# A change to a kernel

A Trainium2 kernel in raw Bass. Each change is traced through the code before it is run; then its result is given, and at the end why.

## The inputs

From the reference program:

~~~python
kernel_name = 'mk_prb_d1_jaxref_r4_e641d0'
_drawn_inputs = setup_inputs
def setup_inputs(seed: int=0):
    np.random.seed(seed)
    _w = jnp.asarray
    def _L0_attn_setup():
        import jax, jax.numpy as jnp
        import numpy as np
        B, S, H, NH = (1, 1024, 256, 16)
        DH = H // NH
        def _split_heads(x):
            b, s, h = x.shape
            return jnp.transpose(x.reshape(b, s, NH, DH), (0, 2, 1, 3))
        key = jax.random.key(seed)
        ks = jax.random.split(key, 9)
        sc = 0.02
        return {'queries': jax.random.normal(ks[0], (B, S, H), jnp.float32), 'keys': jax.random.normal(ks[1], (B, S, H), jnp.float32), 'values': jax.random.normal(ks[2], (B, S, H), jnp.float32), 'Wq_w': jax.random.normal(ks[3], (H, H), jnp.float32) * sc, 'Wq_b': jax.random.normal(ks[4], (H,), jnp.float32) * sc, 'Wk_w': jax.random.normal(ks[5], (H, H), jnp.float32) * sc, 'Wk_b': jax.random.normal(ks[6], (H,), jnp.float32) * sc, 'Wv_w': jax.random.normal(ks[7], (H, H), jnp.float32) * sc, 'Wv_b': jax.random.normal(ks[8], (H,), jnp.float32) * sc}
    _L0_attn_in = _L0_attn_setup()
    def _L0_ffn_setup():
        import jax, jax.numpy as jnp
        import numpy as np
        MAX_VAL = 100.0
        key = jax.random.key(seed)
        k1, k2, k3 = jax.random.split(key, 3)
        B, S, D_IN, D_OUT = (4, 2048, 256, 256)
        x = jax.random.normal(k1, (B, S, D_IN), dtype=jnp.float32)
        weights = jax.random.normal(k2, (D_OUT, D_IN), dtype=jnp.float32)
        scale = jnp.ones((D_OUT,), dtype=jnp.float32)
        bias = jax.random.normal(k3, (D_OUT,), dtype=jnp.float32)
        return {'x': x, 'weights': weights, 'scale': scale, 'bias': bias}
    _L0_ffn_in = _L0_ffn_setup()
    _d = {'L0_attn_queries': _L0_attn_in['queries'], 'L0_attn_keys': _L0_attn_in['keys'], 'L0_attn_values': _L0_attn_in['values'], 'L0_attn_Wq_w': _L0_attn_in['Wq_w'], 'L0_attn_Wq_b': _L0_attn_in['Wq_b'], 'L0_attn_Wk_w': _L0_attn_in['Wk_w'], 'L0_attn_Wk_b': _L0_attn_in['Wk_b'], 'L0_attn_Wv_w': _L0_attn_in['Wv_w'], 'L0_attn_Wv_b': _L0_attn_in['Wv_b'], 'L0_ffn_weights': _L0_ffn_in['weights'], 'L0_ffn_scale': _L0_ffn_in['scale'], 'L0_ffn_bias': _L0_ffn_in['bias']}
    _x0 = _d['L0_attn_queries']
    _d['L0_attn_queries'] = jax.random.normal(jax.random.fold_in(jax.random.key(seed), 1), (16, 1024, 256), dtype=_x0.dtype)
    del _x0
    return _d
def setup_inputs(seed=0):
    import zlib
    import numpy as np
    out = dict(_drawn_inputs(seed))
    spreads = {'L0_ffn_scale': (1.0, 0.2)}
    factors = {'L0_attn_keys': 8.0,
     'L0_attn_values': 8.0,
     'L0_attn_Wq_w': 8.0,
     'L0_attn_Wq_b': 8.0,
     'L0_attn_Wk_w': 8.0,
     'L0_attn_Wk_b': 55.889,
     'L0_attn_Wv_w': 8.0,
     'L0_attn_Wv_b': 64.0}
    for name, (base, spread) in spreads.items():
        noise = np.random.default_rng([zlib.crc32(name.encode()), seed]).standard_normal(out[name].shape)
        drawn = base * np.exp(spread * noise) if base else spread * noise
        out[name] = jnp.asarray(drawn.astype(out[name].dtype))
    for name, factor in factors.items():
        out[name] = (out[name] * factor).astype(out[name].dtype)
    return out
~~~

## The kernel

This version passes the check below. Parts that the changes do not touch are left out, as marked.

~~~python
from contextlib import ExitStack
import concourse.bass as bass
from concourse import mybir
FP32 = mybir.dt.float32
BF16 = mybir.dt.bfloat16
ALU = mybir.AluOpType
ACT = mybir.ActivationFunctionType
AX = mybir.AxisListType
def attention_block(nc: bass.Bass, x, keys_t, values_t, wq_t, bq, wk_t, bk, wv_t, bv, wf_t, scale, bias, out):
    P = 128
    NB, S, H = x.shape
    T = keys_t.shape[1]
    NH = 16
    DH = H // NH
    EPS = 1e-5
    LIMIT = 100.0
    BANK = 512
    IC = H // P
    HALF = NH // 2
    GROUP = 4
    J = H * 4 // S * 4
    NST = S // P
    NTH = T // BANK
    NTC = T // P
    NA = S // BANK
    TERMS = (0, 0, 1, 0, 2, 1)
    KTERMS = (0, 1, 0, 2, 0, 1)
    KS = len(TERMS) * DH
    KM = KS + 3
    QUADS = HALF // GROUP * NA * (NTC // 2)
    UNITS = QUADS * GROUP
    TILES = HALF * NST * NTH
    EXP_SCALE = float(DH) ** -0.5
    ctx = ExitStack()
    with ctx:
        def sb(name, shape, dt):
            return ctx.enter_context(nc.sbuf_tensor(name, shape, dt))
        def sem(name):
            return ctx.enter_context(nc.semaphore(name))
        recip_dram = nc.dram_tensor("recip", (HALF, S), FP32, kind="Internal").ap()
        kstack = sb("kstack", [KM, NH, T], BF16)
        qstack = [sb(f"qstack{i}", [KM, HALF, S], BF16) for i in range(2)]
        vones = sb("vones", [P, NTC, NH, DH, 2], FP32)
        probs = sb("probs", [P, 2 * GROUP, 2 * BANK], FP32)
        parts = sb("parts", [P, 3, 2, S], BF16)
        proj = sb("proj", [P, 2, BANK], FP32)
        mrows = proj[0:3 * HALF, 0, :].bitcast(BF16)
# ... lines 48 to 50 left out
        dense = sb("dense", [P, NA, 2, BANK], FP32)
        base_new = sb("base_new", [P, NA, J * H], FP32)
        base_cur = sb("base_cur", [P, NA, J * H], FP32)
        taken = sb("taken", [P, 2, BANK], FP32)
# ... lines 55 to 61 left out
        mx = sb("mx", [P, NST, HALF, NTH], FP32)
        mneg = sb("mneg", [P, NST, HALF], FP32)
        mrest = sb("mrest", [P, NST, HALF], FP32)
        mparts = sb("mparts", [P, NST, 3, HALF], BF16)
# ... lines 66 to 82 left out
        key_proj = [dense[:, a, :, :] for a in range(NTH)]
        base_bf = base_cur[:, :, :].bitcast(BF16)
        key_parts = [base_bf[:, 0, :].rearrange("p (o t) -> p o t", o=2),
                     base_bf[:, 1, :].rearrange("p (o t) -> p o t", o=2),
                     fin[:, 0, :].bitcast(BF16).rearrange("p (o t) -> p o t", o=2)]
# ... lines 88 to 91 left out
        score_ps = [ctx.enter_context(nc.psum_tensor(f"score_ps{i}", [P, 2 * BANK], FP32)) for i in range(2)]
        value_ps = ctx.enter_context(nc.psum_tensor("value_ps", [P, BANK], FP32))
        RING = 3
        ring = [ctx.enter_context(nc.psum_tensor(f"ring{i}", [P, BANK], FP32)) for i in range(RING)]
# ... lines 96 to 103 left out
        s_kc = sem("s_kc")
        s_ks = sem("s_ks")
# ... lines 106 to 122 left out
        s_qr = sem("s_qr")
        s_qc = sem("s_qc")
        s_split = sem("s_split")
        s_load = [[sem(f"s_load{i}{g}") for g in range(2)] for i in range(2)]
        s_f = sem("s_f")
        s_dense = sem("s_dense")
        s_base = sem("s_base")
        s_badd = sem("s_badd")
        s_bcopy = sem("s_bcopy")
        s_mm = sem("s_mm")
        s_mx = sem("s_mx")
        s_mc = sem("s_mc")
        s_ms = sem("s_ms")
        s_mT = sem("s_mT")
        s_mrow = sem("s_mrow")
        s_rows = [sem(f"s_rows{i}") for i in range(2)]
# ... lines 139 to 150 left out
        def wait(eng, s, value):
            if not (isinstance(value, int) and value <= 0):
                eng.wait_ge(s, value)
        def quad_of(q):
            return q // (NA * NTC // 2), q // (NTC // 2) % NA, q % (NTC // 2)
        def ring_order(jobs, first):
            return [(*job, (first + n) % RING) for n, job in enumerate(jobs)]
        AHEAD = [(kind, a, i) for a in range(NA) for kind in ("turn", "project", "dense") for i in range(2)]
        AHEAD_UNITS = [18 + i * 3 for i in range(len(AHEAD))]
        AHEAD_TIME = {"turn": 0.25, "project": 0.95, "dense": 1.1}
        LEAD = 12
        ROWS_UNIT = 60
        KEY_JOBS = ring_order([(n // 2, n % 2) for n in range(2 * NTH)], 0)
        SCALE_BANK = len(KEY_JOBS) % RING
        FIRST_JOBS = ring_order(AHEAD, len(KEY_JOBS) + 1)
        VALUE_JOBS = ring_order([(n,) for n in range(NTC // 2)], len(KEY_JOBS) + 1 + len(AHEAD))
        assert (len(KEY_JOBS) + 1 + len(VALUE_JOBS)) % RING == 0 and len(AHEAD) % RING == 0 and LEAD % RING == 0
        def ring_jobs(ahead):
            weight = [1.0] * UNITS
            if ahead:
                weight[:20] = [0.75] * 20
                for job, i in zip(AHEAD, AHEAD_UNITS):
                    weight[i] += AHEAD_TIME[job[0]]
            steps, n, order = [], LEAD, 0
            for i in range(UNITS):
                upto = LEAD + round(TILES * sum(weight[:i + 1]) / sum(weight))
                jobs = [("max", k, 0) for k in range(n, upto)]
                n = upto
                if ahead:
                    jobs += [job for job, at in zip(AHEAD, AHEAD_UNITS) if at == i]
                if i == ROWS_UNIT:
                    jobs.append(("rows", 0, 0))
                steps.append([(*job, (order + k) % RING) for k, job in enumerate(jobs)])
                order += len(jobs)
            assert n == TILES + LEAD and order % RING == 0
            return steps
        LAST_BANK = [next(i for i, jobs in enumerate(ring_jobs(ahead)) if ("max", TILES - 1) in [j[:2] for j in jobs])
                     for ahead in (False, True)]
        assert max(LAST_BANK) < ROWS_UNIT
        def place(b, hh, n):
            if n >= TILES:
                if hh == 1 and isinstance(b, int) and b == NB - 1:
                    return None
                b, hh, n = (b, 1, n - TILES) if hh == 0 else (b + 1, 0, n - TILES)
            return b, hh, n // (NST * NTH), n // NTH % NST, n % NTH
        def run(eng, half_step):
            half_step(0, 0, None, None, False)
            half_step(0, 1, (0, 0), None, True)
            with eng.Fori(1, NB - 1) as b:
                half_step(b, 0, (b - 1, 1), (b - 1, 0), False)
                half_step(b, 1, (b, 0), (b - 1, 1), True)
            half_step(NB - 1, 0, (NB - 2, 1), (NB - 2, 0), False)
            half_step(NB - 1, 1, (NB - 1, 0), (NB - 2, 1), False)
            half_step(None, None, (NB - 1, 1), (NB - 1, 0), False)
            half_step(None, None, None, (NB - 1, 1), False)
        block = ctx.enter_context(nc.Block())
        @block.sync
        def _(sp):
            def load_x(b):
                sp.dma_start(xin[:, :, :, :], x[b].rearrange("(a p j) c -> p a j c", p=P, j=J)).then_inc(s_xin, 16)
# ... lines 211 to 216 left out
            def pack_sums(b, hh):
                first, second = fixed((b * 4 + hh * 2 + 2) * 16), fixed((b * 4 + hh * 2 + 2) * 16)
                sp.wait_ge(s_gather[0], first)
                sp.wait_ge(s_gather[1], second)
                sp.dma_start(sums[:, :], fin[0:P:DH, 1, :]).then_inc(s_pack, 16)
# ... lines 222 to 226 left out
            def load_queries(b, hh, g):
                stack(qstack[hh], g * GROUP, [parts[:, k, hh, :] for k in range(3)], g, TERMS, s_load[hh][g])
            def gather(b, hh, a):
                before, now = fixed((b * 2 + hh) * 16), fixed(b * 8 + hh * 4 + a + 1)
                if a == 0:
                    wait(sp, s_out, before)
                sp.wait_ge(s_taken, now)
                g = a // NA
                sp.dma_start(fin[g * 64:(g + 1) * 64, :, (a % NA) * BANK:(a % NA + 1) * BANK],
                             taken[:, a % 2, :]).then_inc(s_gather[a % 2], 16)
# ... lines 237 to 255 left out
            load_queries(0, 0, 0)
            sp.wait_ge(s_kd, 4 * 16 * len(TERMS))
            def half_step(b, hh, att, last, ahead):
                if last:
                    gather(*last, 3)
                if b is not None:
                    load_queries(b, hh, 1)
                if last:
                    pack_sums(*last)
                if b is not None and hh == 0 and not (isinstance(b, int) and b == NB - 1):
                    sp.wait_ge(s_badd, b * 4 + 4)
                    load_x(b + 1)
                if last:
                    spread_reciprocals(*last)
                    fb, fh = last
                    result = out[fb].rearrange("(f p j) c -> f p (j c)", f=2, p=P)[fh]
                    sp.wait_ge(s_res, fb * 2 + fh + 1)
                    sp.dma_start(result, fin[:, 1, :]).then_inc(s_out, 16)
                if b is not None and hh == 1:
                    sp.wait_ge(s_badd, b * 4 + 4)
                    sp.dma_start(base_cur[:, :, :], base_new[:, :, :]).then_inc(s_bcopy, 16)
                if att:
                    gather(*att, 0)
                    gather(*att, 1)
                if b is not None and hh == 0:
                    load_queries(b, 1, 0)
                if ahead:
                    sp.wait_ge(s_split, b * NA + 2 * NA)
                    load_queries(b + 1, 0, 0)
                if att:
                    gather(*att, 2)
                if b is not None:
                    sp.wait_ge(s_mrow, b * 2 + hh + 1)
                    sp.dma_start(qstack[hh][KS:KM, :, :], mrows).then_inc(s_rows[hh], 16)
            run(sp, half_step)
            sp.wait_ge(s_out, NB * 2 * 16)
        @block.tensor
        def _(pe):
            users = []
            def bank(b, n, s, per, k, shift=0):
                if len(users) >= RING:
                    s0, per0, k0, shift0 = users[-RING]
                    pe.wait_ge(s0, (b + shift0) * per0 + k0)
                assert n == len(users) % RING
                users.append((s, per, k, shift))
                return ring[n]
            def scores(b, hh, u, c):
                g, a, tp = quad_of(u // GROUP)
                h = g * GROUP + u % GROUP
                if c == 0:
                    if u == 0:
                        if isinstance(b, int) and b == 0 and hh == 0:
                            pe.wait_ge(s_ones, 2)
                        pe.wait_ge(s_rows[hh], b * 16 + 16)
                    wait(pe, s_probs, b * 2 * UNITS + hh * UNITS + u - 1)
                tc = 2 * tp + c
                mm = pe.matmul(score_ps[u % 2][:, c * BANK:(c + 1) * BANK],
# ... lines 313 to 329 left out
            def maxima(b, hh, n, to):
                where = place(b, hh, n)
                if where is None:
                    assert to == len(users) % RING
                    users.append(users[-RING])
                    return
                nb, nh, h, st, th = where
                if n % (TILES // 2) == 0:
                    pe.wait_ge(s_load[nh][h // GROUP], nb * 16 * len(TERMS) + 16 * len(TERMS))
                ps = bank(b, to, s_mx, 2 * TILES, hh * TILES + n + 1)
                pe.matmul(ps[:, :], qstack[nh][0:KS, h, st * P:(st + 1) * P],
                          kstack[0:KS, nh * HALF + h, th * BANK:(th + 1) * BANK],
                          start=True, stop=True).then_inc(s_mm, 1)
            def turn_maxima(b, hh, to):
                ps = bank(b, to, s_mrow, 2, hh + 1)
                pe.wait_ge(s_ms, b * 2 + hh + 1)
                rows = ps[0:3 * HALF, :].bitcast(BF16)
                for st in range(NST):
                    mm = pe.transpose(rows[:, st * P:(st + 1) * P], mparts[:, st, :, :], identb[:, :])
                mm.then_inc(s_mT, 1)
# ... lines 350 to 393 left out
            for n, to in VALUE_JOBS:
# ... lines 395 to 402 left out
                mm.then_inc(s_vp, 1)
            pe.wait_ge(s_kd, 4 * 16 * len(TERMS))
            for n in range(LEAD):
                maxima(-1, 1, TILES + n, n % RING)
            def half_step(b, hh, att, last, ahead):
                if b is not None and hh == 0:
                    users[-RING:] = [(s, per, k, shift - 1) for s, per, k, shift in users[-RING:]]
                steps = ring_jobs(ahead)
                for i in range(UNITS):
                    q, u = i // GROUP, i % GROUP
                    jobs = steps[i] if b is not None else []
                    def ring_work(some):
                        for kind, a, k, to in some:
                            if kind == "max":
                                maxima(b, hh, a, to)
                            elif kind == "rows":
                                turn_maxima(b, hh, to)
                            else:
                                next_batch(b, kind, a, k, to)
                    if att:
                        scores(*att, i, 0)
                    ring_work(jobs[0:1])
                    if att:
                        scores(*att, i, 1)
                    ring_work(jobs[1:2])
                    if u % 2 and (last if q == 0 else att):
                        weigh(*(last if q == 0 else att), (q - 1) % QUADS, u // 2)
                    ring_work(jobs[2:])
            run(pe, half_step)
        @block.scalar
        def _(act):
            def exponentials(b, hh, u):
                q = u // GROUP
                if u % GROUP == 0:
                    wait(act, s_pv, b * 2 * QUADS + hh * QUADS + q - 1)
                act.wait_ge(s_scores, b * 2 * UNITS + hh * UNITS + u + 1)
                nc.scalar.activation(probs[:, q % 2 * GROUP + u % GROUP, :], score_ps[u % 2][:, :],
                                     ACT.Exp, scale=EXP_SCALE).then_inc(s_probs, 1)
            def take(b, hh, a):
                wait(act, s_gather[a % 2], (b * 4 + hh * 2 + a // 2) * 16)
                act.wait_ge(s_pv, b * 2 * QUADS + hh * QUADS + 4 * a + 4)
                nc.scalar.activation(taken[:, a % 2, :], value_ps[:, :], ACT.Copy).then_inc(s_taken, 1)
            def take_job(b, hh, ahead, kind, a, i, src):
                if kind == "turn":
                    if i == 0:
                        wait(act, s_f, (b + 1) * 4 + a * 2)
                    act.wait_ge(s_xT, (b + 1) * 4 + a * 2 + i + 1)
                    nc.scalar.activation(xnT[:, i, :], ring[src][:, :], ACT.Copy).then_inc(s_xTc, 1)
                if kind == "project":
                    if i == 0:
                        wait(act, s_split, (b + 1) * NA + a)
                        if a == 0:
                            wait(act, s_rows[0], (b + 1) * 16)
                            wait(act, s_rows[1], b * 16)
                    act.wait_ge(s_q, (b + 1) * 4 + a * 2 + i + 1)
                    nc.scalar.activation(proj[:, i, :], ring[src][:, :], ACT.Relu,
                                         bias=bq_sb[:, i:i + 1]).then_inc(s_qr, 1)
                if kind == "rows":
                    act.wait_ge(s_mT, b * 2 + hh + 1)
                    wait(act, s_split, (b + 2 if ahead else b + 1) * NA)
                    wait(act, s_rows[1 - hh], (b + hh) * 16)
                    nc.scalar.activation(mrows, ring[src][0:3 * HALF, :].bitcast(BF16),
                                         ACT.Copy).then_inc(s_mrow, 1)
            act.wait_ge(s_wk, 48)
            for n, (a, oc, src) in enumerate(KEY_JOBS):
                act.wait_ge(s_kp, n + 1)
                nc.scalar.activation(key_proj[a][:, oc, :], ring[src][:, :], ACT.Relu,
                                     bias=bk_sb[:, oc:oc + 1]).then_inc(s_kr, 1)
            act.wait_ge(s_wq, 32)
            for kind, a, i, src in FIRST_JOBS:
                take_job(-1, 1, True, kind, a, i, src)
            act.wait_ge(s_id, 6)
            for n, src in VALUE_JOBS:
                act.wait_ge(s_vp, n + 1)
                nc.scalar.activation(vones[:, 2 * n:2 * n + 2, :, :, 0],
                                     ring[src][:, :].rearrange("p (i h d) -> p i h d", i=2, d=DH),
                                     ACT.Relu).then_inc(s_vr, 1)
            def half_step(b, hh, att, last, ahead):
                steps = ring_jobs(ahead)
                for i in range(UNITS):
                    if att:
                        exponentials(*att, i)
                    if b is not None:
                        for kind, a, k, src in steps[i]:
                            take_job(b, hh, ahead, kind, a, k, src)
                    if last and i == GROUP - 1:
                        take(*last, 3)
                    if att and i % (4 * GROUP) == GROUP - 1 and i > GROUP:
                        take(*att, i // (4 * GROUP) - 1)
            run(act, half_step)
        @block.vector
        def _(dve):
            def reduce_bank(b, hh, n, src):
                where = place(b, hh, n)
                if where is None:
                    return
                h, st, th = where[2:]
                dve.wait_ge(s_mm, b * 2 * TILES + hh * TILES + n + 1)
                nc.vector.tensor_reduce(mx[:, st, h, th:th + 1], ring[src][:, :], AX.X, ALU.max).then_inc(s_mx, 1)
            def split_maxima(b, hh):
                step = b * 8 + hh * 4
                dve.wait_ge(s_mx, b * 2 * TILES + (hh + 1) * TILES)
                nc.vector.tensor_reduce(mneg[:, :, :], mx[:, :, :, :], AX.X, ALU.max, negate=True).then_inc(s_mc, 1)
                wait(dve, s_mT, b * 2 + hh)
                dve.wait_ge(s_mc, step + 1)
                nc.vector.tensor_copy(mparts[:, :, 0, :], mneg[:, :, :]).then_inc(s_mc, 1)
                dve.wait_ge(s_mc, step + 2)
                nc.vector.tensor_tensor(mrest[:, :, :], mneg[:, :, :], mparts[:, :, 0, :], ALU.subtract).then_inc(s_mc, 1)
                dve.wait_ge(s_mc, step + 3)
                nc.vector.tensor_copy(mparts[:, :, 1, :], mrest[:, :, :]).then_inc(s_mc, 1)
                dve.wait_ge(s_mc, step + 4)
                nc.vector.tensor_tensor(mparts[:, :, 2, :], mrest[:, :, :], mparts[:, :, 1, :],
                                        ALU.subtract).then_inc(s_ms, 1)
            def statistics(b, a, j):
                if (a, j) == (0, 0):
                    dve.wait_ge(s_xin, (b + 1) * 16 + 16)
                nc.vector.bn_stats(stats[:, a, j, :], xin[:, a, j, :]).then_inc(s_stats, 1)
            def aggregate(a, j):
                nc.vector.bn_aggr(meanvar[:, a, j, :], stats[:, a, j, :]).then_inc(s_mv, 1)
# ... lines 522 to 530 left out
            def clip(b, a, i, src):
                if a == 0 and i == 0:
                    wait(dve, s_badd, (b + 1) * 4)
                dve.wait_ge(s_f, (b + 1) * 4 + a * 2 + i + 1)
                nc.vector.tensor_scalar(dense[:, a, i, :], ring[src][:, :], LIMIT, -LIMIT,
                                        ALU.min, ALU.max).then_inc(s_dense, 1)
            def reciprocals(b, hh):
                dve.wait_ge(s_pack, (b * 2 + hh + 1) * 16)
                nc.vector.reciprocal(sums[:, :], sums[:, :]).then_inc(s_rec, 1)
            def split_keys(a):
                hi, mid, lo = (part[:, :, a * BANK:(a + 1) * BANK] for part in key_parts)
                rest = key_proj[a]
                dve.wait_ge(s_kr, 2 * a + 2)
                nc.vector.tensor_copy(hi, rest).then_inc(s_kc, 1)
                dve.wait_ge(s_kc, 3 * a + 1)
                nc.vector.tensor_tensor(rest, rest, hi, ALU.subtract).then_inc(s_kc, 1)
                dve.wait_ge(s_kc, 3 * a + 2)
                nc.vector.tensor_copy(mid, rest).then_inc(s_kc, 1)
                dve.wait_ge(s_kc, 3 * a + 3)
                nc.vector.tensor_tensor(lo, rest, mid, ALU.subtract).then_inc(s_ks, 1)
            nc.vector.memset(kstack[KS:KM, 0, :], 1.0).then_inc(s_ones, 1)
            ROW_TILES = [(a, j) for a in range(NA) for j in range(J)]
            for a, j in ROW_TILES:
# ... lines 554 to 580 left out
            for kind, a, i, src in FIRST_JOBS:
                if kind == "dense":
                    clip(-1, a, i, src)
            for n in range(LEAD):
                reduce_bank(-1, 1, TILES + n, n % RING)
            def half_step(b, hh, att, last, ahead):
                steps = ring_jobs(ahead)
                for i in range(UNITS):
                    q, u = i // GROUP, i % GROUP
                    if ahead and i < 8:
                        statistics(b, *ROW_TILES[i])
                    if ahead and i in (5, 9):
                        dve.wait_ge(s_stats, (b + 1) * 8 + i - 1)
                    if b is not None:
                        for kind, a, k, src in steps[i]:
                            if kind == "max":
                                reduce_bank(b, hh, a, src)
                                if a == TILES - 1:
                                    split_maxima(b, hh)
                            if kind == "dense":
                                clip(b, a, k, src)
                    if ahead and 5 <= i < 13:
                        aggregate(*ROW_TILES[i - 5])
                    if ahead and 12 <= i < 20:
                        normalise(b, *ROW_TILES[i - 12])
                    if last and q == 2 and u == 1:
                        reciprocals(*last)
            run(dve, half_step)
        @block.gpsimd
        def _(pool):
            def tt(dst, in0, in1, op):
                return nc.gpsimd.tensor_tensor(dst, in0, in1, op)
            def split(dst, src, one, s, before):
                tt(dst[0], src, one, ALU.mult).then_inc(s, 1)
                pool.wait_ge(s, before + 1)
                tt(src, src, dst[0], ALU.subtract).then_inc(s, 1)
                pool.wait_ge(s, before + 2)
                tt(dst[1], src, one, ALU.mult).then_inc(s, 1)
                pool.wait_ge(s, before + 3)
                return tt(dst[2], src, dst[1], ALU.subtract)
# ... lines 621 to 646 left out
            def split_queries(b, a):
                if a == 0:
                    for hh in range(2):
                        for g in range(2):
                            wait(pool, s_load[hh][g], (b + 1) * 16 * len(TERMS))
                pool.wait_ge(s_qr, (b + 1) * 4 + a * 2 + 2)
                split(parts_of(a), proj[:, :, :], ones_block, s_qc, (b + 1) * 6 + a * 3).then_inc(s_split, 1)
            def base(b):
                wait(pool, s_bcopy, (b + 1) * 16)
                for a in range(NA):
                    pool.wait_ge(s_xn, (b + 1) * NA + a + 1)
                    tt(base_new[:, a, :], xin[:, a, :, :].rearrange("p j c -> p (j c)"),
                       xn[:, a, :, :].rearrange("p j c -> p (j c)"), ALU.add).then_inc(s_base, 1)
                for a in range(NA):
                    for i in range(2):
                        if i == 0:
                            pool.wait_ge(s_base, (b + 1) * NA + a + 1)
                        pool.wait_ge(s_dense, (b + 1) * 4 + a * 2 + i + 1)
                        part = base_new[:, a, i * BANK:(i + 1) * BANK]
                        tt(part, part, dense[:, a, i, :], ALU.add).then_inc(s_badd, 1)
            def finish(b, hh):
                pool.wait_ge(s_spread, (b * 2 + hh + 1) * 16)
                tt(fin[:, 0, :], fin[:, 0, :], fin[:, 1, :], ALU.mult).then_inc(s_norm, 1)
                pool.wait_ge(s_norm, b * 2 + hh + 1)
                pool.wait_ge(s_bcopy, b * 16 + 16)
                tt(fin[:, 1, :].rearrange("p (a q j) -> p a q j", a=NA, j=J),
                   base_cur[:, hh, :].rearrange("p (a q j) -> p a q j", a=NA, j=J),
                   fin[:, 0, :].rearrange("p (a j q) -> p a q j", a=NA, j=J), ALU.add).then_inc(s_res, 1)
# ... lines 675 to 686 left out
            for a in range(NA):
                split_queries(-1, a)
            base(-1)
            pool.wait_ge(s_badd, 4)
            nc.gpsimd.memset(kstack[KS:KM, 1:, :], 1.0).then_inc(s_ones, 1)
            pool.wait_ge(s_ones, 2)
            def half_step(b, hh, att, last, ahead):
                if ahead:
                    root(b, 0)
                    root(b, 1)
                if last:
                    finish(*last)
                if ahead:
                    split_queries(b, 0)
                    split_queries(b, 1)
                    base(b)
            run(pool, half_step)
def kernel(**inputs):
# ... lines 705 to 707 left out
    def head_order(a):
        return a.reshape(4, 4, 16, *a.shape[1:]).swapaxes(1, 2).reshape(a.shape)
# ... lines 710 to 726 left out
    args = [nc.dram_tensor(k, v.shape, mybir.dt.from_np(v.dtype), kind="ExternalInput").ap() for k, v in arrays.items()]
    out = nc.dram_tensor("out", g["attn_queries"].shape, FP32, kind="ExternalOutput").ap()
# ... lines 729 to 731 left out
~~~

## The check

Each version is built for the chip and then run in the instruction-level simulator with its race detector on. The run must end, and the outputs must be finite and agree with the reference within bounds. A version can fail by a data race, a semaphore race, a deadlock, NaN or inf, wrong values, a read of memory that it has not written, or a refusal by the build. The simulator fills memory that was never written with NaN and refuses most reads of bytes that still belong to an earlier tile.

## Change 1, to the kernel above

~~~diff
--- before.py
+++ after.py
@@ -30,6 +30,7 @@
     QUADS = HALF // GROUP * NA * (NTC // 2)
     UNITS = QUADS * GROUP
     TILES = HALF * NST * NTH
+    PART = GROUP * NST * NTH
     EXP_SCALE = float(DH) ** -0.5
     ctx = ExitStack()
     with ctx:
@@ -44,11 +45,11 @@
         probs = sb("probs", [P, 2 * GROUP, 2 * BANK], FP32)
         parts = sb("parts", [P, 3, 2, S], BF16)
         proj = sb("proj", [P, 2, BANK], FP32)
-        mrows = proj[0:3 * HALF, 0, :].bitcast(BF16)
+        mrows = sb("mrows", [3 * GROUP, S], BF16)
         xin = sb("xin", [P, NA, J, H], FP32)
         xn = sb("xn", [P, NA, J, H], FP32)
         xnT = sb("xnT", [P, IC, BANK], FP32)
-        dense = sb("dense", [P, NA, 2, BANK], FP32)
+        dense = sb("dense", [P, 2, BANK], FP32)
         base_new = sb("base_new", [P, NA, J * H], FP32)
         base_cur = sb("base_cur", [P, NA, J * H], FP32)
         taken = sb("taken", [P, 2, BANK], FP32)
@@ -60,9 +61,9 @@
         ident = sb("ident", [P, P], FP32)
         identb = sb("identb", [P, P], BF16)
         mx = sb("mx", [P, NST, HALF, NTH], FP32)
-        mneg = sb("mneg", [P, NST, HALF], FP32)
-        mrest = sb("mrest", [P, NST, HALF], FP32)
-        mparts = sb("mparts", [P, NST, 3, HALF], BF16)
+        mneg = sb("mneg", [P, NST, GROUP], FP32)
+        mrest = sb("mrest", [P, NST, GROUP], FP32)
+        mparts = sb("mparts", [P, NST, 3, GROUP], BF16)
         stats = sb("stats", [P, NA, J, 6], FP32)
         meanvar = sb("meanvar", [P, NA, J, 2], FP32)
         rstd = sb("rstd", [P, NA, J], FP32)
@@ -80,7 +81,7 @@
         wv_sb = probs[:, 4, BANK:2 * BANK].rearrange("p (c o) -> p c o", c=IC)
         wft_sb = probs[:, 5, 0:BANK].rearrange("p (c o) -> p c o", c=IC)
         sign_sb = probs[:, 5, BANK:2 * BANK].rearrange("p (c o) -> p c o", c=IC)
-        key_proj = [dense[:, a, :, :] for a in range(NTH)]
+        key_proj = [dense[:, :, :], taken[:, :, :]]
         base_bf = base_cur[:, :, :].bitcast(BF16)
         key_parts = [base_bf[:, 0, :].rearrange("p (o t) -> p o t", o=2),
                      base_bf[:, 1, :].rearrange("p (o t) -> p o t", o=2),
@@ -135,7 +136,7 @@
         s_ms = sem("s_ms")
         s_mT = sem("s_mT")
         s_mrow = sem("s_mrow")
-        s_rows = [sem(f"s_rows{i}") for i in range(2)]
+        s_rows = [[sem(f"s_rows{i}{g}") for g in range(2)] for i in range(2)]
         s_scores = sem("s_scores")
         s_probs = sem("s_probs")
         s_pv = sem("s_pv")
@@ -159,40 +160,47 @@
         AHEAD_UNITS = [18 + i * 3 for i in range(len(AHEAD))]
         AHEAD_TIME = {"turn": 0.25, "project": 0.95, "dense": 1.1}
         LEAD = 12
-        ROWS_UNIT = 60
+        ROWS_AFTER = 2
         KEY_JOBS = ring_order([(n // 2, n % 2) for n in range(2 * NTH)], 0)
         SCALE_BANK = len(KEY_JOBS) % RING
         FIRST_JOBS = ring_order(AHEAD, len(KEY_JOBS) + 1)
         VALUE_JOBS = ring_order([(n,) for n in range(NTC // 2)], len(KEY_JOBS) + 1 + len(AHEAD))
-        assert (len(KEY_JOBS) + 1 + len(VALUE_JOBS)) % RING == 0 and len(AHEAD) % RING == 0 and LEAD % RING == 0
-        def ring_jobs(ahead):
+        assert (len(KEY_JOBS) + 1 + len(VALUE_JOBS)) % RING == 0 and len(AHEAD) % RING == 0
+        def ring_jobs(hh, ahead):
             weight = [1.0] * UNITS
             if ahead:
                 weight[:20] = [0.75] * 20
                 for job, i in zip(AHEAD, AHEAD_UNITS):
                     weight[i] += AHEAD_TIME[job[0]]
-            steps, n, order = [], LEAD, 0
+            first = LEAD - PART
+            order = 0 if hh == 0 else TILES + 2
+            steps, n, turns = [], first, {}
             for i in range(UNITS):
-                upto = LEAD + round(TILES * sum(weight[:i + 1]) / sum(weight))
+                upto = first + round(TILES * sum(weight[:i + 1]) / sum(weight))
                 jobs = [("max", k, 0) for k in range(n, upto)]
                 n = upto
                 if ahead:
                     jobs += [job for job, at in zip(AHEAD, AHEAD_UNITS) if at == i]
-                if i == ROWS_UNIT:
-                    jobs.append(("rows", 0, 0))
+                for group, end in ((1, 0), (0, PART)):
+                    if n >= end:
+                        turns.setdefault(group, i + ROWS_AFTER)
+                    if turns.get(group) == i:
+                        jobs.append(("rows", group, 0))
+                if hh == 1 and i == UNITS - 1:
+                    jobs.append(("skip", 0, 0))
                 steps.append([(*job, (order + k) % RING) for k, job in enumerate(jobs)])
                 order += len(jobs)
-            assert n == TILES + LEAD and order % RING == 0
+            assert n == TILES + first and turns[0] < UNITS
+            assert hh == 0 or order % RING == 0
             return steps
-        LAST_BANK = [next(i for i, jobs in enumerate(ring_jobs(ahead)) if ("max", TILES - 1) in [j[:2] for j in jobs])
-                     for ahead in (False, True)]
-        assert max(LAST_BANK) < ROWS_UNIT
-        def place(b, hh, n):
-            if n >= TILES:
-                if hh == 1 and isinstance(b, int) and b == NB - 1:
-                    return None
-                b, hh, n = (b, 1, n - TILES) if hh == 0 else (b + 1, 0, n - TILES)
-            return b, hh, n // (NST * NTH), n // NTH % NST, n % NTH
+        def exists(b, hh, kind, a):
+            before = a < 0 if kind == "max" else a == 1
+            return not ((b, hh) == (0, 0) and before if isinstance(b, int) and b < NB else
+                        isinstance(b, int) and b == NB and not before)
+        def half_of(b, hh, before):
+            if not before:
+                return b, hh
+            return (b, 0) if hh == 1 else (b - 1, 1)
         def run(eng, half_step):
             half_step(0, 0, None, None, False)
             half_step(0, 1, (0, 0), None, True)
@@ -201,7 +209,7 @@
                 half_step(b, 1, (b, 0), (b - 1, 1), True)
             half_step(NB - 1, 0, (NB - 2, 1), (NB - 2, 0), False)
             half_step(NB - 1, 1, (NB - 1, 0), (NB - 2, 1), False)
-            half_step(None, None, (NB - 1, 1), (NB - 1, 0), False)
+            half_step(NB, 0, (NB - 1, 1), (NB - 1, 0), False)
             half_step(None, None, None, (NB - 1, 1), False)
         block = ctx.enter_context(nc.Block())
         @block.sync
@@ -255,14 +263,20 @@
             sp.wait_ge(s_split, NA)
             load_queries(0, 0, 0)
             sp.wait_ge(s_kd, 4 * 16 * len(TERMS))
+            def write_rows(b, hh, group):
+                sp.wait_ge(s_mrow, b * 4 + hh * 2 + 1 - group)
+                half = half_of(b, hh, group == 1)[1]
+                sp.dma_start(qstack[half][KS:KM, group * GROUP:(group + 1) * GROUP, :],
+                             mrows[:, :]).then_inc(s_rows[half][group], 16)
             def half_step(b, hh, att, last, ahead):
+                more = b is not None and not (isinstance(b, int) and b == NB)
                 if last:
                     gather(*last, 3)
-                if b is not None:
+                if more:
                     load_queries(b, hh, 1)
                 if last:
                     pack_sums(*last)
-                if b is not None and hh == 0 and not (isinstance(b, int) and b == NB - 1):
+                if more and hh == 0 and not (isinstance(b, int) and b == NB - 1):
                     sp.wait_ge(s_badd, b * 4 + 4)
                     load_x(b + 1)
                 if last:
@@ -271,22 +285,22 @@
                     result = out[fb].rearrange("(f p j) c -> f p (j c)", f=2, p=P)[fh]
                     sp.wait_ge(s_res, fb * 2 + fh + 1)
                     sp.dma_start(result, fin[:, 1, :]).then_inc(s_out, 16)
-                if b is not None and hh == 1:
+                if more and hh == 1:
                     sp.wait_ge(s_badd, b * 4 + 4)
                     sp.dma_start(base_cur[:, :, :], base_new[:, :, :]).then_inc(s_bcopy, 16)
                 if att:
                     gather(*att, 0)
+                    write_rows(b, hh, 1)
                     gather(*att, 1)
-                if b is not None and hh == 0:
+                if more and hh == 0:
                     load_queries(b, 1, 0)
                 if ahead:
                     sp.wait_ge(s_split, b * NA + 2 * NA)
                     load_queries(b + 1, 0, 0)
                 if att:
                     gather(*att, 2)
-                if b is not None:
-                    sp.wait_ge(s_mrow, b * 2 + hh + 1)
-                    sp.dma_start(qstack[hh][KS:KM, :, :], mrows).then_inc(s_rows[hh], 16)
+                if more:
+                    write_rows(b, hh, 0)
             run(sp, half_step)
             sp.wait_ge(s_out, NB * 2 * 16)
         @block.tensor
@@ -306,7 +320,8 @@
                     if u == 0:
                         if isinstance(b, int) and b == 0 and hh == 0:
                             pe.wait_ge(s_ones, 2)
-                        pe.wait_ge(s_rows[hh], b * 16 + 16)
+                    if u % (UNITS // 2) == 0:
+                        pe.wait_ge(s_rows[hh][g], b * 16 + 16)
                     wait(pe, s_probs, b * 2 * UNITS + hh * UNITS + u - 1)
                 tc = 2 * tp + c
                 mm = pe.matmul(score_ps[u % 2][:, c * BANK:(c + 1) * BANK],
@@ -328,22 +343,18 @@
                 if c == 1:
                     mm.then_inc(s_pv, 1)
             def maxima(b, hh, n, to):
-                where = place(b, hh, n)
-                if where is None:
-                    assert to == len(users) % RING
-                    users.append(users[-RING])
-                    return
-                nb, nh, h, st, th = where
-                if n % (TILES // 2) == 0:
-                    pe.wait_ge(s_load[nh][h // GROUP], nb * 16 * len(TERMS) + 16 * len(TERMS))
+                nb, half = half_of(b, hh, n < 0)
+                h, st, th = n % TILES // (NST * NTH), n // NTH % NST, n % NTH
+                if n % PART == 0:
+                    pe.wait_ge(s_load[half][h // GROUP], nb * 16 * len(TERMS) + 16 * len(TERMS))
                 ps = bank(b, to, s_mx, 2 * TILES, hh * TILES + n + 1)
-                pe.matmul(ps[:, :], qstack[nh][0:KS, h, st * P:(st + 1) * P],
-                          kstack[0:KS, nh * HALF + h, th * BANK:(th + 1) * BANK],
+                pe.matmul(ps[:, :], qstack[half][0:KS, h, st * P:(st + 1) * P],
+                          kstack[0:KS, half * HALF + h, th * BANK:(th + 1) * BANK],
                           start=True, stop=True).then_inc(s_mm, 1)
-            def turn_maxima(b, hh, to):
-                ps = bank(b, to, s_mrow, 2, hh + 1)
-                pe.wait_ge(s_ms, b * 2 + hh + 1)
-                rows = ps[0:3 * HALF, :].bitcast(BF16)
+            def turn_maxima(b, hh, group, to):
+                ps = bank(b, to, s_mrow, 4, hh * 2 + 1 - group)
+                pe.wait_ge(s_ms, b * 4 + hh * 2 + 1 - group)
+                rows = ps[0:3 * GROUP, :].bitcast(BF16)
                 for st in range(NST):
                     mm = pe.transpose(rows[:, st * P:(st + 1) * P], mparts[:, st, :, :], identb[:, :])
                 mm.then_inc(s_mT, 1)
@@ -402,21 +413,22 @@
                                        start=False, stop=(ic == IC - 1))
                 mm.then_inc(s_vp, 1)
             pe.wait_ge(s_kd, 4 * 16 * len(TERMS))
-            for n in range(LEAD):
-                maxima(-1, 1, TILES + n, n % RING)
             def half_step(b, hh, att, last, ahead):
                 if b is not None and hh == 0:
                     users[-RING:] = [(s, per, k, shift - 1) for s, per, k, shift in users[-RING:]]
-                steps = ring_jobs(ahead)
+                steps = ring_jobs(hh, ahead) if b is not None else [[]] * UNITS
                 for i in range(UNITS):
                     q, u = i // GROUP, i % GROUP
-                    jobs = steps[i] if b is not None else []
+                    jobs = steps[i]
                     def ring_work(some):
                         for kind, a, k, to in some:
-                            if kind == "max":
+                            if kind == "skip" or kind in ("max", "rows") and not exists(b, hh, kind, a):
+                                assert to == len(users) % RING
+                                users.append(users[-RING])
+                            elif kind == "max":
                                 maxima(b, hh, a, to)
                             elif kind == "rows":
-                                turn_maxima(b, hh, to)
+                                turn_maxima(b, hh, a, to)
                             else:
                                 next_batch(b, kind, a, k, to)
                     if att:
@@ -442,7 +454,7 @@
                 wait(act, s_gather[a % 2], (b * 4 + hh * 2 + a // 2) * 16)
                 act.wait_ge(s_pv, b * 2 * QUADS + hh * QUADS + 4 * a + 4)
                 nc.scalar.activation(taken[:, a % 2, :], value_ps[:, :], ACT.Copy).then_inc(s_taken, 1)
-            def take_job(b, hh, ahead, kind, a, i, src):
+            def take_job(b, hh, kind, a, i, src):
                 if kind == "turn":
                     if i == 0:
                         wait(act, s_f, (b + 1) * 4 + a * 2)
@@ -451,17 +463,13 @@
                 if kind == "project":
                     if i == 0:
                         wait(act, s_split, (b + 1) * NA + a)
-                        if a == 0:
-                            wait(act, s_rows[0], (b + 1) * 16)
-                            wait(act, s_rows[1], b * 16)
                     act.wait_ge(s_q, (b + 1) * 4 + a * 2 + i + 1)
                     nc.scalar.activation(proj[:, i, :], ring[src][:, :], ACT.Relu,
                                          bias=bq_sb[:, i:i + 1]).then_inc(s_qr, 1)
-                if kind == "rows":
-                    act.wait_ge(s_mT, b * 2 + hh + 1)
-                    wait(act, s_split, (b + 2 if ahead else b + 1) * NA)
-                    wait(act, s_rows[1 - hh], (b + hh) * 16)
-                    nc.scalar.activation(mrows, ring[src][0:3 * HALF, :].bitcast(BF16),
+                if kind == "rows" and exists(b, hh, kind, a):
+                    act.wait_ge(s_mT, b * 4 + hh * 2 + 1 - a)
+                    wait(act, s_rows[1 - hh][1 - a], (b + hh) * 16)
+                    nc.scalar.activation(mrows[:, :], ring[src][0:3 * GROUP, :].bitcast(BF16),
                                          ACT.Copy).then_inc(s_mrow, 1)
             act.wait_ge(s_wk, 48)
             for n, (a, oc, src) in enumerate(KEY_JOBS):
@@ -470,7 +478,7 @@
                                      bias=bk_sb[:, oc:oc + 1]).then_inc(s_kr, 1)
             act.wait_ge(s_wq, 32)
             for kind, a, i, src in FIRST_JOBS:
-                take_job(-1, 1, True, kind, a, i, src)
+                take_job(-1, 1, kind, a, i, src)
             act.wait_ge(s_id, 6)
             for n, src in VALUE_JOBS:
                 act.wait_ge(s_vp, n + 1)
@@ -478,13 +486,12 @@
                                      ring[src][:, :].rearrange("p (i h d) -> p i h d", i=2, d=DH),
                                      ACT.Relu).then_inc(s_vr, 1)
             def half_step(b, hh, att, last, ahead):
-                steps = ring_jobs(ahead)
+                steps = ring_jobs(hh, ahead) if b is not None else [[]] * UNITS
                 for i in range(UNITS):
                     if att:
                         exponentials(*att, i)
-                    if b is not None:
-                        for kind, a, k, src in steps[i]:
-                            take_job(b, hh, ahead, kind, a, k, src)
+                    for kind, a, k, src in steps[i]:
+                        take_job(b, hh, kind, a, k, src)
                     if last and i == GROUP - 1:
                         take(*last, 3)
                     if att and i % (4 * GROUP) == GROUP - 1 and i > GROUP:
@@ -493,17 +500,16 @@
         @block.vector
         def _(dve):
             def reduce_bank(b, hh, n, src):
-                where = place(b, hh, n)
-                if where is None:
-                    return
-                h, st, th = where[2:]
+                h, st, th = n % TILES // (NST * NTH), n // NTH % NST, n % NTH
                 dve.wait_ge(s_mm, b * 2 * TILES + hh * TILES + n + 1)
                 nc.vector.tensor_reduce(mx[:, st, h, th:th + 1], ring[src][:, :], AX.X, ALU.max).then_inc(s_mx, 1)
-            def split_maxima(b, hh):
-                step = b * 8 + hh * 4
-                dve.wait_ge(s_mx, b * 2 * TILES + (hh + 1) * TILES)
-                nc.vector.tensor_reduce(mneg[:, :, :], mx[:, :, :, :], AX.X, ALU.max, negate=True).then_inc(s_mc, 1)
-                wait(dve, s_mT, b * 2 + hh)
+            def split_maxima(b, hh, group):
+                before = b * 4 + hh * 2 - group
+                step = b * 16 + hh * 8 - 4 * group
+                dve.wait_ge(s_mx, b * 2 * TILES + hh * TILES + (1 - group) * PART)
+                nc.vector.tensor_reduce(mneg[:, :, :], mx[:, :, group * GROUP:(group + 1) * GROUP, :],
+                                        AX.X, ALU.max, negate=True).then_inc(s_mc, 1)
+                wait(dve, s_mT, before)
                 dve.wait_ge(s_mc, step + 1)
                 nc.vector.tensor_copy(mparts[:, :, 0, :], mneg[:, :, :]).then_inc(s_mc, 1)
                 dve.wait_ge(s_mc, step + 2)
@@ -529,10 +535,9 @@
                 if j == J - 1:
                     ins.then_inc(s_xn, 1)
             def clip(b, a, i, src):
-                if a == 0 and i == 0:
-                    wait(dve, s_badd, (b + 1) * 4)
+                wait(dve, s_badd, (b + 1) * 4 + a * 2 + i - 1)
                 dve.wait_ge(s_f, (b + 1) * 4 + a * 2 + i + 1)
-                nc.vector.tensor_scalar(dense[:, a, i, :], ring[src][:, :], LIMIT, -LIMIT,
+                nc.vector.tensor_scalar(dense[:, i, :], ring[src][:, :], LIMIT, -LIMIT,
                                         ALU.min, ALU.max).then_inc(s_dense, 1)
             def reciprocals(b, hh):
                 dve.wait_ge(s_pack, (b * 2 + hh + 1) * 16)
@@ -581,24 +586,21 @@
             for kind, a, i, src in FIRST_JOBS:
                 if kind == "dense":
                     clip(-1, a, i, src)
-            for n in range(LEAD):
-                reduce_bank(-1, 1, TILES + n, n % RING)
             def half_step(b, hh, att, last, ahead):
-                steps = ring_jobs(ahead)
+                steps = ring_jobs(hh, ahead) if b is not None else [[]] * UNITS
                 for i in range(UNITS):
                     q, u = i // GROUP, i % GROUP
                     if ahead and i < 8:
                         statistics(b, *ROW_TILES[i])
                     if ahead and i in (5, 9):
                         dve.wait_ge(s_stats, (b + 1) * 8 + i - 1)
-                    if b is not None:
-                        for kind, a, k, src in steps[i]:
-                            if kind == "max":
-                                reduce_bank(b, hh, a, src)
-                                if a == TILES - 1:
-                                    split_maxima(b, hh)
-                            if kind == "dense":
-                                clip(b, a, k, src)
+                    for kind, a, k, src in steps[i]:
+                        if kind == "max" and exists(b, hh, kind, a):
+                            reduce_bank(b, hh, a, src)
+                            if (a + 1) % PART == 0:
+                                split_maxima(b, hh, int(a < 0))
+                        if kind == "dense":
+                            clip(b, a, k, src)
                     if ahead and 5 <= i < 13:
                         aggregate(*ROW_TILES[i - 5])
                     if ahead and 12 <= i < 20:
@@ -657,13 +659,13 @@
                     pool.wait_ge(s_xn, (b + 1) * NA + a + 1)
                     tt(base_new[:, a, :], xin[:, a, :, :].rearrange("p j c -> p (j c)"),
                        xn[:, a, :, :].rearrange("p j c -> p (j c)"), ALU.add).then_inc(s_base, 1)
-                for a in range(NA):
-                    for i in range(2):
-                        if i == 0:
-                            pool.wait_ge(s_base, (b + 1) * NA + a + 1)
-                        pool.wait_ge(s_dense, (b + 1) * 4 + a * 2 + i + 1)
-                        part = base_new[:, a, i * BANK:(i + 1) * BANK]
-                        tt(part, part, dense[:, a, i, :], ALU.add).then_inc(s_badd, 1)
+            def add_dense(b, a):
+                for i in range(2):
+                    if i == 0:
+                        pool.wait_ge(s_base, (b + 1) * NA + a + 1)
+                    pool.wait_ge(s_dense, (b + 1) * 4 + a * 2 + i + 1)
+                    part = base_new[:, a, i * BANK:(i + 1) * BANK]
+                    tt(part, part, dense[:, i, :], ALU.add).then_inc(s_badd, 1)
             def finish(b, hh):
                 pool.wait_ge(s_spread, (b * 2 + hh + 1) * 16)
                 tt(fin[:, 0, :], fin[:, 0, :], fin[:, 1, :], ALU.mult).then_inc(s_norm, 1)
@@ -686,7 +688,9 @@
                 root(-1, a)
             for a in range(NA):
                 split_queries(-1, a)
-            base(-1)
+                if a == 0:
+                    base(-1)
+                add_dense(-1, a)
             pool.wait_ge(s_badd, 4)
             nc.gpsimd.memset(kstack[KS:KM, 1:, :], 1.0).then_inc(s_ones, 1)
             pool.wait_ge(s_ones, 2)
@@ -697,9 +701,10 @@
                 if last:
                     finish(*last)
                 if ahead:
-                    split_queries(b, 0)
-                    split_queries(b, 1)
                     base(b)
+                    for a in range(NA):
+                        split_queries(b, a)
+                        add_dense(b, a)
             run(pool, half_step)
 def kernel(**inputs):
     import numpy as np
~~~

### Trace

1. Diff, in order.
 - Constants: `PART` is added.
 - Buffers: `mrows` gets its own [12, 1024] BF16 buffer. `dense` loses its `a` axis. `mneg`, `mrest` and `mparts` shrink to GROUP heads. `key_proj[1]` becomes `taken`.
 - Semaphores: `s_rows` becomes 2x2.
 - Schedule: `ring_jobs(hh, ahead)` starts at `LEAD - PART` and places two "rows" jobs. `exists` and `half_of` replace `place`. `run` passes NB in the first tail step.
 - SP: `write_rows` is called twice per half step.
 - PE: `scores` waits for rows per group. `maxima` and `turn_maxima` are re-indexed. The LEAD preamble is gone.
 - ACT: the project waits on `s_rows` go, and the rows waits change.
 - DVE: `split_maxima` works per group, and `clip` waits for each `s_badd`.
 - Pool: `add_dense` is split off `base` and interleaved with `split_queries`.

2. Constants. S = T = 1024, H = 256, DH = 16, HALF = 8, GROUP = 4, NST = 8, NTH = 2, NA = 2, NTC = 8, J = 4. QUADS = 2*2*4 = 16, UNITS = 64, TILES = 128, PART = 64, first = 12 - 64 = -52.

3. Space and operands. `dense` drops from 8 KiB to 4 KiB per partition, while `mrows` adds 2 KiB, so the total falls. `mrows` starts at its own first partition with 12 rows, matching `3 * GROUP`. The ACT copy reads BF16 from PSUM and writes SBUF, which the Trainium skill's PSUM page allows (any dtype on reads). The transpose output is 8 slices of 128 BF16 = 2 KiB, one bank. Legal.

4. Ring order. Before the half steps there are 4 + 1 + 12 + 4 = 21 users, and 21 % 3 = 0. Half 0 adds 128 + 2 = 130 jobs, so half 1 starts at order 130. Without ahead, half 1 adds 131, giving 261; with ahead it adds 143, giving 273. Both are multiples of 3, so the asserts hold.

5. Does `key_proj[1] = taken` collide? `take` first writes `taken` in a half step with `last` or at unit 19 of one with `att`, after `s_pv` has moved. By then the stacked keys exist, because PE passed `s_kd`. No collision appears.

6. Can `clip` on the two-slot `dense` stall in the preamble? `clip(-1, 0, 0)` and `clip(-1, 0, 1)` wait for -1 and 0, so they skip. `clip(-1, 1, 0)` waits for `s_badd` 1, which `add_dense(-1, 0)` gives. That follows `split_queries(-1, 0)` and `base(-1)` on Pool, and neither needs a clip of a = 1. `clip(-1, 1, 1)` waits for 2. It moves on, and each slot is rewritten only after its add has completed.

7. Half step (0, 0), att None, not ahead. Each unit adds two tiles, so n after unit i is -52 + 2(i + 1). The 52 negative tiles fail `exists`; PE copies `users[-RING]` and DVE skips them. Tile 63 is in unit 57, so "rows" group 0 is in unit 59. `split_maxima(0, 0, 0)` waits for `s_mx` 64, `s_mc` step 0, and no `s_mT`. `turn_maxima` waits for `s_ms` 1, ACT waits for `s_mT` 1, and `write_rows(0, 0, 0)` waits for `s_mrow` 1, then raises `s_rows[0][0]` to 16. The numbers agree. Since att is None, `write_rows(..., 1)` is not called here, so `s_rows[0][1]` stays 0.

8. Half step (0, 1), att (0, 0), ahead True. When does PE turn group 1 of half (0, 0)? The weights sum to 20*0.75 + 44 + 4*(0.25 + 0.95 + 1.1) = 68.2. Extra work sits at units 18, 21, 24, 27, 30, 33 for a = 0. Cumulative weights:
 - through 17: 13.5; 18: 14.5; 19: 15.25; 20: 16.25
 - 21: 17.5; 22: 18.5; 23: 19.5; 24: 21.45
 - 25: 22.45; 26: 23.45; 27: 25.4; 28: 26.4
 - 29: 27.4; 30: 29.5

 At unit 29, 128*27.4/68.2 = 51.43 rounds to 51, so n = -1. At unit 30, 128*29.5/68.2 = 55.37 rounds to 55, so n = 3. `n >= end` with end 0 is first true at i = 30, and `turns.setdefault(group, i + ROWS_AFTER)` gives unit 32. Tile -1, the last of group 1, is itself issued in unit 30.

9. Which score unit needs those rows? `scores(0, 0, 32, 0)`: `quad_of(8)` has g = 8 // 8 = 1. The line `if u % (UNITS // 2) == 0:` is true at 32, so PE executes `pe.wait_ge(s_rows[hh][g], b * 16 + 16)`, meaning `s_rows[0][1] >= 16`.

10. Does the turn precede the wait on PE? The loop body for i = 32 is `if att: scores(*att, i, 0)`, then `ring_work(jobs[0:1])`, then the second score, and so on. The "rows" job is in `steps[32]`, after the scores wait in the same queue. PE therefore blocks on `s_rows[0][1]` before issuing `turn_maxima(0, 1, 1, to)`.

11. Can anything else raise `s_rows[0][1]`? Its only incrementer in the printed code is `write_rows` with group 1 and half 0, called in a half step with hh = 1. That call, `write_rows(0, 1, 1)`, waits for `s_mrow` 0 + 2 + 1 - 1 = 2. `s_mrow` was 1 after step 7. The second increment is the ACT rows job of unit 32, which waits for `s_mT` 2. That increment rides on the last transpose of the turn stuck behind PE's wait. The cycle is PE scores 32 -> SP DMA -> ACT copy -> PE turn 32. The sequencer executes a wait in queue order, so nothing passes it.

12. Is the non-ahead case different? There n reaches 0 at i = 25 and the turn is at 27, before 32, so it works. Only ahead steps, the first being (0, 1), hit the cycle. The asserts check `turns[0] < UNITS` and nothing about `turns[1]`.

13. Does PE reach unit 32 first? Its unit 0 wait, `s_rows[0][0] >= 16`, is met by step 7. SP's copy to `base_cur` needs `s_badd` 4, met in the preamble, and SP's gather 0 needs `take` at unit 19. ACT's project wait, `s_split` 2, is met. `clip(0, 0, 0)` waits for `s_badd` 3, also met. Pool's `base(0)` waits for `s_bcopy` 16, which SP issues before its gathers. Nothing earlier stalls.

14. Other races. `mparts` is rewritten only after `wait(dve, s_mT, before)`; `before` is 1 for (0, 1, 1), and the earlier turn raised it. ACT rewrites `mrows` for (0, 1, 1) after `wait(act, s_rows[1 - hh][1 - a], (b + hh) * 16)`, i.e. `s_rows[0][0] >= 16`, the previous DMA's full count. Both close. Parts of `scores`, `stack`, `next_batch`, `weigh`, `normalise` and `root` are left out; the cycle does not rest on them.

15. Weighing. The preamble and half step (0, 0) show no fault in the printed lines. The cycle at unit 32 of (0, 1) is certain on every schedule, as it follows from program order on PE and a single incrementer. The forecast is a hang.

Verdict before the run: it deadlocks (chance of passing: 3 in 100).

### Result

The version deadlocked.

~~~text
DeadlockException: Deadlock detected!
simulate(): machine quiescent with 17 timeline(s) still parked — deadlock:
  core 0 I-126: parked on SemWait { wait: SyncWait { sync_type: semaphore, id: 144, ant_name: Some("s_mrow"), wait_mode: sem_ge_imm, wait_value: Some(2), wait_reg: None }, receive_overhead_ns: 0 }
  core 0 I-5330: parked on SemWait { wait: SyncWait { sync_type: semaphore, id: 149, ant_name: Some("s_scores"), wait_mode: sem_ge_imm, wait_value: Some(33), wait_reg: None }, receive_overhead_ns: 8 }
  core 0 I-7032: parked on SemWait { wait: SyncWait { sync_type: semaphore, id: 139, ant_name: Some("s_mm"), wait_mode: sem_ge_imm, wait_value: Some(134), wait_reg: None }, receive_overhead_ns: 7 }
  core 0 I-9220: parked on SemWait { wait: SyncWait { sync_type: semaphore, id: 135, ant_name: Some("s_dense"), wait_mode: sem_ge_imm, wait_value: Some(6), wait_reg: None }, receive_overhead_ns: 35 }
[cut]
~~~

## Why change 1 failed

Another version passed the same check. Against the failing version (the hunks that bear on the fault; 4 others are left out):

~~~diff
--- before.py
+++ after.py
@@ -157,9 +157,9 @@
         def ring_order(jobs, first):
             return [(*job, (first + n) % RING) for n, job in enumerate(jobs)]
         AHEAD = [(kind, a, i) for a in range(NA) for kind in ("turn", "project", "dense") for i in range(2)]
-        AHEAD_UNITS = [18 + i * 3 for i in range(len(AHEAD))]
+        AHEAD_UNITS = [22 + i * 3 for i in range(len(AHEAD))]
         AHEAD_TIME = {"turn": 0.25, "project": 0.95, "dense": 1.1}
-        LEAD = 12
+        LEAD = 15
         ROWS_AFTER = 2
         KEY_JOBS = ring_order([(n // 2, n % 2) for n in range(2 * NTH)], 0)
         SCALE_BANK = len(KEY_JOBS) % RING
@@ -169,7 +169,7 @@
         def ring_jobs(hh, ahead):
             weight = [1.0] * UNITS
             if ahead:
-                weight[:20] = [0.75] * 20
+                weight[:20] = [0.9] * 20
                 for job, i in zip(AHEAD, AHEAD_UNITS):
                     weight[i] += AHEAD_TIME[job[0]]
             first = LEAD - PART
@@ -190,7 +190,7 @@
                     jobs.append(("skip", 0, 0))
                 steps.append([(*job, (order + k) % RING) for k, job in enumerate(jobs)])
                 order += len(jobs)
-            assert n == TILES + first and turns[0] < UNITS
+            assert n == TILES + first and turns[1] < UNITS // 2 - 1 and turns[0] < UNITS
             assert hh == 0 or order % RING == 0
             return steps
         def exists(b, hh, kind, a):
~~~

The rule comes from the code: PE must issue `turn_maxima` for group 1 before the score unit that needs its rows. In `scores`, `if u % (UNITS // 2) == 0:` makes unit 32 wait for `s_rows[hh][g]`, here `s_rows[0][1] >= 16`. In ahead half step (0, 1), `turns.setdefault(group, i + ROWS_AFTER)` puts that turn in unit 32, after `scores(*att, i, 0)` in the same queue. Only `write_rows(0, 1, 1)` raises the semaphore. It needs `s_mrow` 2, which needs the ACT copy, which needs that turn.

The message agrees. `s_mrow` 2 is that SP wait. `s_scores` 33 is ACT at unit 32. `s_mm` 134 = 128 + 5 + 1 is DVE waiting for tile 5: round(128*30.5/68.2) = 57 tiles by unit 31 leaves n = 5. `s_dense` 6 is Pool waiting for the unit 33 clip. PE's own line is cut, so its wait is likely `s_rows01`.

The repair sets `LEAD = 15`, `22 + i * 3` and 0.9 weights. In the ahead half step n is -1 after unit 27 and 2 after unit 28, so the turn lands in unit 30, before the wait. This cures the cycle; the new assert on `turns[1]` only guards it. A chip would hang too, since these are program waits on an in-order queue (not run).

The trace in hindsight. The forecast was right. Steps 8 to 11 decided it: n = -1 after unit 29 and 3 after unit 30, the turn in unit 32, the unit 32 wait, and the single incrementer.

Recounted: the weight sum 68.2, ring orders 130, 261 and 273, `s_mrow` 2, `s_mT` `before` 1, and `clip` waits -1, 0, 1, 2 and 3.

The result settles step 13: everything before unit 32 of (0, 1) ran, since ACT is parked on `s_scores` 33 and DVE on `s_mm` 134. DVE also passed the `mparts` rewrite of step 14, in unit 30. The result does not test the `mrows` rewrite of step 14, nor step 12: in half step (0, 0) the group 1 turn does not exist and `att` is None.

Step 13 partly passes over left-out lines of `stack`, `normalise` and `root`, as step 14 says. No second fault was named.

To carry over. When a software-pipelined schedule moves a producer into the same loop that waits for its result, compute for every schedule variant the unit where the producer is issued and compare it with the unit of the wait on that in-order queue.
